# A change to a kernel

A Trainium2 kernel in Tile for eight cores. Each change is traced through the code before it is run; then its result is given, and at the end why.

## The inputs

From the reference program:

~~~python
kernel_name = 'mk_cond_seq_d1_seqx_r2_18eb6f'
_drawn_inputs = setup_float32
def setup_float32(seed: int=0):
    np.random.seed(seed)
    _w = jnp.asarray
    def _rec_inputs():
        import jax
        import jax.numpy as jnp
        _rk = jax.random.key(0)
        x = -0.0003929 + 0.9999 * jax.random.normal(jax.random.fold_in(_rk, 1), (8, 512, 512), jnp.float32)
        _lenS = 512 - jax.random.randint(jax.random.fold_in(_rk, 7), (8,), 0, max(1, 512 // 4) + 1, jnp.int32)
        _lenS2 = 512 - jax.random.randint(jax.random.fold_in(_rk, 8), (8,), 0, max(1, 512 // 4) + 1, jnp.int32)
        cond_256 = -0.0209273 + 1.04763 * jax.random.normal(jax.random.fold_in(_rk, 11), (8, 128), jnp.float32)
        return (x, cond_256)
    x, cond_256 = _rec_inputs()
    def _L0_cond_setup():
        import jax, jax.numpy as jnp
        import numpy as np
        EPS = 1e-06
        def act_quant(x):
            scale = 127.0 / jnp.clip(jnp.max(jnp.abs(x), axis=-1, keepdims=True), 1e-05, None)
            return jnp.clip(jnp.round(x * scale), -128.0, 127.0) / scale
        def weight_quant(w):
            scale = 1.0 / jnp.clip(jnp.mean(jnp.abs(w)), 1e-05, None)
            return jnp.clip(jnp.round(w * scale), -1.0, 1.0) / scale
        key = jax.random.key(0)
        k0, k1, k2, k3, k4 = jax.random.split(key, 5)
        B, S, D, FF, C = (4, 2048, 512, 2048, 128)
        return {'x': jax.random.normal(k0, (B, S, D), jnp.float32), 'cond': jax.random.normal(k1, (B, C), jnp.float32), 'norm_w': jax.random.normal(k2, (D, C), jnp.float32) * 0.02, 'up_w': jax.random.normal(k3, (2 * FF, D), jnp.float32) * 0.02, 'down_w': jax.random.normal(k4, (D, FF), jnp.float32) * 0.02}
    _L0_cond_all = _L0_cond_setup()
    _L0_cond_in = {k: v for k, v in _L0_cond_all.items() if k in ('norm_w', 'up_w', 'down_w')}
    del _L0_cond_all
    return {'x': x, 'cond_256': cond_256, 'L0_cond_norm_w': _L0_cond_in['norm_w'], 'L0_cond_up_w': _L0_cond_in['up_w'], 'L0_cond_down_w': _L0_cond_in['down_w']}
def setup_float32(seed=0):
    import zlib
    import numpy as np
    out = dict(_drawn_inputs(seed))
    spreads = {}
    factors = {}
    for name, (base, spread) in spreads.items():
        noise = np.random.default_rng([zlib.crc32(name.encode()), seed]).standard_normal(out[name].shape)
        drawn = base * np.exp(spread * noise) if base else spread * noise
        out[name] = jnp.asarray(drawn.astype(out[name].dtype))
    for name, factor in factors.items():
        out[name] = (out[name] * factor).astype(out[name].dtype)
    return out
def setup_inputs():
    return {k: jnp.asarray(v).astype(jnp.bfloat16) for k, v in setup_float32(0).items()}
~~~

## The kernel

This version passes the check below.

~~~python
from concourse import bass, mybir
from concourse.masks import make_identity
ACT = mybir.ActivationFunctionType
OP = mybir.AluOpType
AX = mybir.AxisListType
ENG = mybir.EngineType
BF16 = mybir.dt.bfloat16
FP16 = mybir.dt.float16
FP32 = mybir.dt.float32
I16 = mybir.dt.int16
ALL = ("core_a", "core_b", "hbm")
P = 128
NT = 4
KT = 4
MAGIC = 1536.0
def input_shard_spec():
    return {
        "x": (ALL, None, None),
        "cond_256": (ALL, None),
        "L0_cond_up_w": (ALL, None),
        "L0_cond_down_w": (None, ALL),
    }
def kernel(tc, ins, outs):
    nc = tc.nc
    x, cond = ins["x"], ins["cond_256"]
    nw, up, down = ins["L0_cond_norm_w"], ins["L0_cond_up_w"], ins["L0_cond_down_w"]
    out = outs[0]
    groups = [list(range(8))]
    engines = {ENG.PE, ENG.DVE, ENG.Activation, ENG.Pool, ENG.SP}
    with (
        tc.sbuf_pool(name="const", bufs=1) as cp,
        tc.sbuf_pool(name="work", bufs=3) as wp,
        tc.psum_pool(name="ps", bufs=2) as pp,
    ):
        up0a = cp.tile([P, 8, 2, 128], BF16, name="up0a")
        up0b = cp.tile([P, 8, 2, 128], BF16, name="up0b")
        upT = [None] + [cp.tile([P, 8, KT, 128], BF16, name=f"upT{i}") for i in range(1, 4)]
        dnT = cp.tile([P, 8, 2, 512], FP16, name="dnT")
        stat = cp.tile([P, 8], FP32, name="stat")
        pieces = [(0, 0, 512), (1, 0, 512), (2, 0, 512), (3, 0, 256), (3, 256, 256)]
        yg = [cp.tile([P, 8, w], BF16, name=f"yg{i}") for i, (_, _, w) in enumerate(pieces)]
        with (
            tc.collective(
                replica_groups=groups,
                shared_outs=[t[:] for t in (up0a, up0b, *upT[1:], dnT, stat, *yg)],
                sems=7 + len(pieces),
            ) as cc,
            tc.manual_schedule(engines=engines),
        ):
            s_up, s_up0b = cc.sems[0:4], cc.sems[4]
            s_stat, s_dn, s_y = cc.sems[5], cc.sems[6], cc.sems[7:]
            def bcast(dst, src, sem):
                inc = cc.remote_dma_broadcast_einops(
                    dst, src, remote_sem=sem, repeat="R p f -> S p R f"
                )
                trig = cc.last_trigger
                cc.wait_inc(sem, inc, acquire=[dst])
                return trig
            x_sb = cp.tile([P, NT, 512], BF16, name="x_sb")
            up_sb = cp.tile([P, 4, 512], BF16, name="up_sb")
            dn_sb = cp.tile([P, 4, 256], BF16, name="dn_sb")
            nw_sb = cp.tile([P, KT, 128], BF16, name="nw_sb")
            cond_sb = cp.tile([P, 128], BF16, name="cond_sb")
            upr = up[:, :].rearrange("(f p) d -> p f d", p=P)
            xr = x[0].rearrange("(g p) d -> p g d", p=P)
            nc.sync.dma_start(out=up_sb[:, 0:1], in_=upr[:, 0:1])
            nc.scalar.dma_start(out=x_sb[:, 0:1], in_=xr[:, 0:1])
            nc.sync.dma_start(out=cond_sb[:], in_=cond[0:1, :].to_broadcast([P, 128]))
            nc.scalar.dma_start(out=nw_sb[:], in_=nw[:, :].rearrange("(p k) c -> p k c", k=KT))
            nc.sync.dma_start(out=x_sb[:, 1:2], in_=xr[:, 1:2])
            nc.sync.dma_start(out=up_sb[:, 1:2], in_=upr[:, 1:2])
            nc.sync.dma_start(out=up_sb[:, 2:3], in_=upr[:, 2:3])
            warm = cp.tile([P, 512], BF16, name="warm")
            nc.vector.memset(warm[:], 0.5)
            ident = cp.tile([P, P], BF16, name="ident")
            make_identity(nc, ident[:])
            ident_h = cp.tile([P, P], FP16, name="ident_h")
            nc.vector.tensor_copy(ident_h[:], ident[:])
            ident_f = cp.tile([P, P], FP32, name="ident_f")
            nc.vector.tensor_copy(ident_f[:], ident[:])
            ones = cp.tile([P, P], FP32, name="ones")
            nc.vector.memset(ones[:], 1.0)
            def warmup(n):
                wt = pp.tile([P, 512], FP32, name="po")
                for i in range(n):
                    nc.tensor.matmul(wt[:], warm[:, 0:128], warm[:], start=True, stop=True)
            eps = cp.tile([P, 1], FP32, name="eps")
            nc.vector.memset(eps[:], 1e-6)
            pre = cp.tile([P, 1], FP32, name="pre")
            nc.scalar.activation(pre[:], eps[:], ACT.Sqrt)
            upk = up_sb[:].rearrange("p f (c k) -> p f k c", k=KT)
            mine = [cp.tile([P, KT, 128], BF16, name=f"mineU{f}") for f in range(4)]
            tps = [None] * 4
            def up_transpose(f):
                tps[f] = pp.tile([P, KT, 128], BF16, name="tp")
                for k in range(KT):
                    nc.tensor.transpose(tps[f][:, k], upk[:, f, k], ident[:])
            def up_send(f, eng, sem, k0=0, k1=KT, dst=None):
                op = nc.scalar.copy if eng is nc.scalar else nc.vector.tensor_copy
                ev = op(mine[f][:, k0:k1], tps[f][:, k0:k1])
                dst = upT[f] if dst is None else dst
                bcast(
                    dst[:].rearrange("p r k c -> p r (k c)"),
                    mine[f][:, k0:k1].rearrange("p k c -> p (k c)"),
                    sem,
                )
                return ev
            def after(dma, ev):
                tc.add_manual_dep(
                    dma.ins, ev.ins.name,
                    mybir.DependencyInfo(mybir.DependencyClass.Sync, mybir.DependencyReason.DATA),
                    reason="leave the DMA engines to the weight broadcasts",
                )
            ss = cp.tile([P, NT], FP32, name="ss")
            rstd = cp.tile([P, NT], FP32, name="rstd")
            cs = cp.tile([P, KT], FP32, name="cs")
            hT = cp.tile([P, KT, NT, 128], BF16, name="hT")
            def ssq(g):
                sq = wp.tile([P, 512], BF16, name="sq")
                nc.scalar.activation(sq[:], x_sb[:, g], ACT.Square, accum_out=ss[:, g:g + 1])
            neg_half = cp.tile([P, 2], FP32, name="neg_half")
            nc.vector.memset(neg_half[:], -0.5)
            rms = cp.tile([P, NT], FP32, name="rms")
            xns = [None] * NT
            def rstd_act(g):
                sl = slice(g, g + 1)
                nc.scalar.activation(rms[:, sl], ss[:, sl], ACT.Sqrt, bias=eps[:], scale=1.0 / 512)
                nc.vector.reciprocal(rstd[:, sl], rms[:, sl])
            def rstd_pool(sl):
                nc.vector.tensor_scalar(rms[:, sl], ss[:, sl], 1.0 / 512, 1e-6, OP.mult, OP.add)
                nc.gpsimd.tensor_tensor(rstd[:, sl], rms[:, sl], neg_half[:], OP.pow)
            def xnorm(g):
                xns[g] = wp.tile([P, 512], BF16, name="xn")
                nc.vector.tensor_scalar(xns[g][:], x_sb[:, g], rstd[:, g:g + 1], None, OP.mult)
            def col_scale(k):
                junk = wp.tile([P, 128], FP32, name="junk")
                nc.vector.tensor_tensor_reduce(
                    out=junk[:], in0=nw_sb[:, k], in1=cond_sb[:], op0=OP.mult, op1=OP.add,
                    scale=1.0, scalar=1.0, accum_out=cs[:, k:k + 1],
                )
            xts = [None] * NT
            def x_transpose(g):
                xts[g] = pp.tile([P, KT, 128], BF16, name="tp")
                xk = xns[g][:].rearrange("p (c k) -> p k c", k=KT)
                for k in range(KT):
                    nc.tensor.transpose(xts[g][:, k], xk[:, k], ident[:])
            def x_evac(g, k0=0, k1=KT):
                nc.vector.tensor_tensor(
                    hT[:, k0:k1, g], xts[g][:, k0:k1],
                    cs[:, k0:k1].unsqueeze(2).to_broadcast([P, k1 - k0, 128]), OP.mult
                )
            warmup(4)
            up_transpose(0)
            up_send(0, nc.vector, s_up[0], 0, 2, up0a)
            up_send(0, nc.vector, s_up0b, 2, 4, up0b)
            ssq(0)
            warmup(3)
            col_scale(0)
            col_scale(1)
            rstd_act(0)
            xnorm(0)
            col_scale(2)
            col_scale(3)
            x_transpose(0)
            x_evac(0, 0, 2)
            x_evac(0, 2, 4)
            ssq(1)
            rstd_act(1)
            xnorm(1)
            up_transpose(1)
            ev1 = up_send(1, nc.scalar, s_up[1])
            nc.scalar.activation(pre[:], eps[:], ACT.Gelu)
            after(nc.sync.dma_start(out=up_sb[:, 3:4], in_=upr[:, 3:4]), ev1)
            asum = cp.tile([P, 1], FP32, name="asum")
            junk2 = cp.tile([P, 1024], BF16, name="junk2")
            def dn_abs():
                nc.scalar.activation(
                    junk2[:], dn_sb[:].rearrange("p f c -> p (f c)"), ACT.Abs, accum_out=asum[:]
                )
                bcast(stat[:].rearrange("p (r f) -> p r f", f=1), asum[:], s_stat)
            mean = cp.tile([P, 1], FP32, name="mean")
            dq = cp.tile([P, 1024], FP16, name="dq")
            mineD = cp.tile([P, 2, 512], FP16, name="mineD")
            tot1 = cp.tile([P, 1], FP32, name="tot1")
            wsc = cp.tile([P, 1], FP32, name="wsc")
            pms = []
            def dn_total():
                nc.vector.tensor_reduce(out=tot1[:], in_=stat[:], axis=AX.X, op=OP.add)
            def dn_mean():
                pms.append(pp.tile([P, 1], FP32, name="tp"))
                nc.tensor.matmul(pms[0][:], ones[:], tot1[:], start=True, stop=True)
            def dn_quant():
                nc.vector.tensor_scalar(mean[:], pms[0][:], 1.0 / (512 * 2048), 1e-5, OP.mult, OP.max)
                nc.vector.reciprocal(wsc[:], mean[:])
                nc.vector.tensor_scalar(
                    dq[:], dn_sb[:].rearrange("p f c -> p (f c)"), wsc[:], MAGIC, OP.mult, OP.add
                )
                nc.vector.tensor_scalar(dq[:], dq[:], MAGIC + 1, MAGIC - 1, OP.min, OP.max)
            pts = [None] * 2
            def dn_transpose(f):
                pts[f] = pp.tile([P, KT, 128], FP16, name="tp")
                for d in range(4):
                    nc.tensor.transpose(
                        pts[f][:, d], dq[:, d * 256 + f * 128: d * 256 + f * 128 + 128], ident_h[:]
                    )
            def dn_evac(f):
                nc.vector.tensor_scalar(
                    mineD[:, f], pts[f][:].rearrange("p k c -> p (k c)"), -MAGIC, None, OP.add
                )
            def dn_send():
                bcast(
                    dnT[:].rearrange("p r f c -> p r (f c)"),
                    mineD[:].rearrange("p f c -> p (f c)"),
                    s_dn,
                )
            hbuf = [cp.tile([P, 16, 128], BF16, name=f"h{g}") for g in range(NT)]
            qbuf = [cp.tile([P, 16, 128], BF16, name=f"q{g}") for g in range(NT)]
            amax = [cp.tile([P, 512], BF16, name=f"amax{g}") for g in range(NT)]
            def wup(j, r, k):
                if j:
                    return upT[j][:, r, k]
                return up0a[:, r, k] if k < 2 else up0b[:, r, k - 2]
            def up_half(g, j, r0, t, k0=0, k1=KT):
                for r in range(4):
                    for k in range(k0, k1):
                        nc.tensor.matmul(
                            t[:, r], wup(j, r0 + r, k), hT[:, k, g],
                            start=(r == 0 and k == 0), stop=(r == 3 and k == KT - 1),
                        )
            def gated(g, j, gp, vp, mid=None):
                ge = wp.tile([P, 512], FP32, name="ge")
                nc.scalar.activation(ge[:], gp[:].rearrange("p r c -> p (r c)"), ACT.Gelu)
                if mid is not None:
                    mid()
                hq = hbuf[g][:].rearrange("p (r f) c -> p r f c", f=4)[:, :, j]
                nc.vector.tensor_tensor(
                    hq, vp[:], ge[:].rearrange("p (r c) -> p r c", r=4), OP.mult
                )
                am = amax[g]
                ab = am if j == 0 else wp.tile([P, 512], BF16, name="ab")
                nc.vector.tensor_scalar(
                    ab[:].rearrange("p (r c) -> p r c", r=4).bitcast(I16),
                    hq.bitcast(I16), 0x7FFF, None, OP.bitwise_and,
                )
                if j:
                    nc.vector.tensor_tensor(am[:], am[:], ab[:], OP.max)
            def up_tiles():
                return [pp.tile([P, 4, 128], FP32, name=n) for n in ("gp", "vp")]
            def seq(*fs):
                return lambda: [f() for f in fs]
            def up_quad(g, j, pe=None, mid=None):
                gp, vp = up_tiles()
                up_half(g, j, 4, gp)
                if pe is not None:
                    pe()
                up_half(g, j, 0, vp)
                gated(g, j, gp, vp, mid)
            def up_first():
                t0, t1 = up_tiles(), up_tiles()
                up_half(0, 0, 4, t0[0], 0, 2)
                up_half(0, 0, 0, t0[1], 0, 2)
                x_transpose(1)
                x_evac(1)
                up_half(0, 0, 4, t0[0], 2, 4)
                up_half(0, 0, 0, t0[1], 2, 4)
                gated(0, 0, *t0)
                up_transpose(2)
                ev2 = up_send(2, nc.scalar, s_up[2])
                after(nc.sync.dma_start(out=x_sb[:, 2:4], in_=xr[:, 2:4]), ev2)
                nc.sync.dma_start(out=dn_sb[:], in_=down[:, :].rearrange("(f p) d -> p f d", p=P))
                up_half(1, 0, 4, t1[0])
                up_half(1, 0, 0, t1[1])
                gated(1, 0, *t1)
            cdeq = [cp.tile([P, 1], FP32, name=f"cdeq{g}") for g in range(NT)]
            scol = [cp.tile([P, 1], FP32, name=f"scol{g}") for g in range(NT)]
            sbc = [cp.tile([P, 128], FP32, name=f"sbc{g}") for g in range(NT)]
            a1s = [cp.tile([P, 128], BF16, name=f"a1_{g}") for g in range(NT)]
            def fold(g):
                am = amax[g]
                nc.vector.tensor_tensor(am[:, 0:256], am[:, 0:256], am[:, 256:512], OP.max)
                nc.vector.tensor_tensor(a1s[g][:], am[:, 0:128], am[:, 128:256], OP.max)
            cts = [None] * NT
            def col_transpose(g):
                cts[g] = pp.tile([P, 128], BF16, name="tp")
                nc.tensor.transpose(cts[g][:], a1s[g][:], ident[:])
            def col(g):
                a2 = wp.tile([P, 1], FP32, name="a2")
                nc.vector.tensor_reduce(out=a2[:], in_=cts[g][:], axis=AX.X, op=OP.max)
                a3 = wp.tile([P, 1], FP32, name="a3")
                nc.vector.tensor_scalar(a3[:], a2[:], 1e-5, 1.0 / 127.0, OP.max, OP.mult)
                nc.vector.reciprocal(scol[g][:], a3[:])
                nc.vector.tensor_scalar(cdeq[g][:], a3[:], mean[:], None, OP.mult)
            def scale_bc(g):
                t = pp.tile([P, 128], FP32, name="tp")
                nc.tensor.transpose(t[:], scol[g][:].to_broadcast([P, 128]), ident_f[:])
                nc.scalar.copy(sbc[g][:], t[:])
            qis = {}
            def quant(g, j):
                qis[g, j] = wp.tile([P, 4, 128], I16, name="qi")
                nc.vector.tensor_tensor(
                    qis[g, j][:], hbuf[g][:, 4 * j:4 * j + 4],
                    sbc[g][:].unsqueeze(1).to_broadcast([P, 4, 128]), OP.mult,
                )
            def conv(g, j, eng=None):
                op = nc.vector.tensor_copy if eng is nc.vector else nc.scalar.copy
                op(qbuf[g][:, 4 * j:4 * j + 4], qis[g, j][:])
            pos = {}
            def down_mm(g, i0, i1, c0=0, w=512):
                if i0 == 0:
                    pos[g, c0] = pp.tile([P, 512], FP32, name="po")
                po = pos[g, c0]
                for i in range(i0, i1):
                    nc.tensor.matmul(
                        po[:, 0:w], qbuf[g][:, i], dnT[:, i // 2, i % 2, c0:c0 + w],
                        start=(i == 0), stop=(i == 15),
                    )
            def finish(n):
                g, c0, w = pieces[n]
                y = cp.tile([P, w], BF16, name=f"y{n}")
                nc.vector.scalar_tensor_tensor(
                    y[:], pos[g, c0][:, 0:w], cdeq[g][:], x_sb[:, g, c0:c0 + w], OP.mult, OP.add
                )
                bcast(yg[n][:], y[:], s_y[n])
                nc.sync.dma_start(
                    out=out[:, g * 128:(g + 1) * 128, c0:c0 + w].rearrange("r p d -> p r d"),
                    in_=yg[n][:],
                )
            up_first()
            up_quad(0, 1)
            up_quad(1, 1, pe=lambda: up_transpose(3))
            up_send(3, nc.scalar, s_up[3])
            up_quad(0, 2)
            ssq(2)
            ssq(3)
            rstd_pool(slice(2, 4))
            dn_abs()
            up_quad(1, 2)
            xnorm(2)
            xnorm(3)
            up_quad(0, 3, pe=lambda: x_transpose(2), mid=lambda: x_evac(2))
            dn_total()
            fold(0)
            dn_mean()
            dn_quant()
            up_quad(1, 3, pe=lambda: x_transpose(3), mid=lambda: x_evac(3))
            fold(1)
            dn_transpose(0)
            dn_evac(0)
            dn_transpose(1)
            dn_evac(1)
            dn_send()
            up_quad(2, 0, pe=seq(lambda: col_transpose(0), lambda: col_transpose(1)),
                    mid=seq(lambda: col(0), lambda: col(1)))
            up_quad(2, 1, pe=seq(lambda: scale_bc(0), lambda: scale_bc(1)))
            quant(0, 0)
            up_quad(2, 2)
            conv(0, 0)
            quant(0, 1)
            quant(0, 2)
            up_quad(2, 3)
            conv(0, 1)
            conv(0, 2)
            fold(2)
            quant(0, 3)
            up_quad(3, 0)
            conv(0, 3)
            quant(1, 0)
            down_mm(0, 0, 4)
            col_transpose(2)
            down_mm(0, 4, 12)
            conv(1, 0)
            col(2)
            quant(1, 1)
            conv(1, 1)
            scale_bc(2)
            down_mm(0, 12, 16)
            quant(1, 2)
            conv(1, 2)
            quant(1, 3)
            conv(1, 3)
            finish(0)
            up_quad(3, 1)
            quant(2, 0)
            conv(2, 0)
            quant(2, 1)
            conv(2, 1)
            down_mm(1, 0, 16)
            finish(1)
            up_quad(3, 2)
            quant(2, 2)
            up_quad(3, 3)
            conv(2, 2)
            fold(3)
            quant(2, 3)
            conv(2, 3)
            down_mm(2, 0, 6)
            col_transpose(3)
            col(3)
            down_mm(2, 6, 11)
            scale_bc(3)
            down_mm(2, 11, 16)
            quant(3, 0)
            conv(3, 0)
            quant(3, 1)
            conv(3, 1)
            finish(2)
            quant(3, 2)
            conv(3, 2)
            quant(3, 3)
            conv(3, 3, nc.vector)
            down_mm(3, 0, 16, 0, 256)
            finish(3)
            down_mm(3, 0, 16, 256, 256)
            finish(4)
~~~

## The check

Each version is built for the chip and then run in the instruction-level simulator with its race detector on. The run must end, and the outputs must be finite and agree with the reference within bounds. A version can fail by a data race, a semaphore race, a deadlock, NaN or inf, wrong values, a read of memory that it has not written, or a refusal by the build. The simulator fills memory that was never written with NaN and refuses most reads of bytes that still belong to an earlier tile. Tile gives a tile its slot at its first write; tiles of one tag take their slots in the order in which the code first writes them, while other ready work may be reordered; a deadlock over slots is found when the kernel is built.

## Change 1, to the kernel above

~~~diff
--- before.py
+++ after.py
@@ -1,4 +1,5 @@
 from concourse import bass, mybir
+from concourse.libnrt import ArmIdentity, get_dma_mask_from_physical
 from concourse.masks import make_identity
 ACT = mybir.ActivationFunctionType
 OP = mybir.AluOpType
@@ -13,6 +14,17 @@
 NT = 4
 KT = 4
 MAGIC = 1536.0
+ARMS = 512
+def chip_of(arm):
+    first = int(arm) - int(arm) % 8
+    return [ArmIdentity(first + i, n=ARMS) for i in range(8)]
+def root_of(arm):
+    (root,) = [core for core in chip_of(arm) if core.logical % 8 == 0]
+    return root
+def engine_mask(arm, root):
+    return get_dma_mask_from_physical(int(arm) % 128, int(root) % 128)
+def arrivals(root):
+    return sum(engine_mask(core, root).bit_count() for core in chip_of(root))
 def input_shard_spec():
     return {
         "x": (ALL, None, None),
@@ -314,17 +326,31 @@
                         po[:, 0:w], qbuf[g][:, i], dnT[:, i // 2, i % 2, c0:c0 + w],
                         start=(i == 0), stop=(i == 15),
                     )
+            ys = {}
             def finish(n):
                 g, c0, w = pieces[n]
                 y = cp.tile([P, w], BF16, name=f"y{n}")
                 nc.vector.scalar_tensor_tensor(
                     y[:], pos[g, c0][:, 0:w], cdeq[g][:], x_sb[:, g, c0:c0 + w], OP.mult, OP.add
                 )
-                bcast(yg[n][:], y[:], s_y[n])
-                nc.sync.dma_start(
-                    out=out[:, g * 128:(g + 1) * 128, c0:c0 + w].rearrange("r p d -> p r d"),
-                    in_=yg[n][:],
-                )
+                ys[n] = y
+            def collect():
+                for arm in tc.SwitchCoreId([ENG.Pool], n=ARMS):
+                    rank = arm.logical % 8
+                    root = root_of(arm)
+                    for n in range(len(pieces)):
+                        cc.remote_dma(
+                            yg[n][:, rank], ys[n][:], remote_sem=s_y[n],
+                            pid=root.pa.pnc, routing_id=root.pa.rid,
+                            dma_engine_mask=engine_mask(arm, root),
+                        )
+                        if rank == 0:
+                            cc.wait_inc(s_y[n], arrivals(root), acquire=[yg[n][:]])
+                for n, (g, c0, w) in enumerate(pieces):
+                    nc.sync.dma_start(
+                        out=out[:, g * 128:(g + 1) * 128, c0:c0 + w].rearrange("r p d -> p r d"),
+                        in_=yg[n][:],
+                    )
             up_first()
             up_quad(0, 1)
             up_quad(1, 1, pe=lambda: up_transpose(3))
@@ -412,3 +438,4 @@
             finish(3)
             down_mm(3, 0, 16, 256, 256)
             finish(4)
+            collect()
~~~

### Trace

1. The hunks in order.
 - Imports: `ArmIdentity` and `get_dma_mask_from_physical` are added. No buffer is touched.
 - Helpers: `ARMS = 512`, `chip_of`, `root_of`, `engine_mask`, `arrivals`. This is host arithmetic only.
 - `finish(n)`: the `bcast(yg[n][:], y[:], s_y[n])` and the store to `out` go; `ys[n] = y` comes. It touches `y0..y4`, `yg0..yg4` and `s_y[0..4]`.
 - `collect()`: a Pool switch over 512 arms with `cc.remote_dma` into `yg[n][:, rank]`, a wait on `s_y[n]` when `rank == 0`, then five stores on the sync queue.
 - The last hunk calls `collect()` after `finish(4)`.

2. The helpers, by hand. Arm 0 gives `first = 0` and arms 0 to 7. Arm 13 gives `13 - 5 = 8` and arms 8 to 15. Arm 511 gives 504 to 511. `(root,) = [...]` unpacks exactly one core if the logical numbers of an aligned group of eight cover each residue once. A logical numbering that permutes cores inside a chip keeps that true. `ArmIdentity` itself is not printed, so its mapping is taken as the names say. `int(arm) % 128` reduces to the 128 cores of a node (16 chips of 8), which agrees with the hierarchy.

3. `finish`. Trip n=0: g=0, c0=0, w=512, and y0 is [128, 512] BF16, written by `scalar_tensor_tensor` from `pos[0, 0]`. Trip n=3: `pos[3, 0][:, 0:256]`. Trip n=4: `pos[3, 256]`, w=256. The PSUM reads and the `po` order are unchanged. Could a later `y` overwrite an earlier one before its send, now that all sends come at the end? The names are `y0` to `y4` in a pool with `bufs=1`, so each has a slot of its own, and no new tile is allocated. The sources survive until `collect()`.

4. Sends, as the switch runs them. On rank 0, n=0: `yg[0][:, 0]` is [128, 512], and `ys[0][:]` is [128, 512]. On rank 3, n=2, the target is `yg[2][:, 3]`, [128, 512]. On rank 7, n=4, it is `yg[4][:, 7]`, [128, 256] from a [128, 256] source. Shapes agree, and the eight targets of one piece are disjoint columns. No two senders write the same bytes of the root. BF16 goes to BF16, so no cast is asked for.

5. Who is the destination? `pid=root.pa.pnc, routing_id=root.pa.rid` names the root in every arm. Eight slices of `yg[n]` therefore land on rank 0, and none is addressed to ranks 1 to 7. The removed `bcast` was the only other writer of `yg`: `dst` was `yg[n][:]` with the pattern `S p R f`, filling all eight slices on each core. No other printed line writes `yg`. This decides what the stores may read, and step 8 takes it up.

6. The semaphore count on the root. `cc.wait_inc(s_y[n], arrivals(root), ...)` waits for the sum over eight cores of the bits in each sender's mask. The Trainium skill says that each participating engine's last descriptor adds one and that only the full count means all data landed. Summing the masks means that the root waits for every engine of every sender, provided that `remote_dma` posts one increment per mask bit; its body is not printed. Every piece has its own semaphore, so an early arrival for n=1 cannot fill the wait for n=0. Could the same `wait_inc` in 64 root arms accumulate a host-side target? Those lines are not printed, so it is left open.

7. Could the root's waits close a circle? Rank 0 sends piece 0, waits on `s_y[0]`, then sends piece 1. Ranks 1 to 7 have no `wait_inc` in their arms: they send 0, 1, 2, 3, 4 once `ys[n]` is written. Nothing that they need comes from the root's later pieces, since weights, `stat` and `dnT` are exchanged before `finish`. The root's Pool queue stalls only until its peers have sent, so there is no cycle. The waits that went with the removed block, on `s_y` in ranks 1 to 7, have no peers' increments there either, so those waits leave nothing hanging on those cores.

8. The stores. They stand outside the `for arm` loop and have no test of rank:
 `for n, (g, c0, w) in enumerate(pieces): nc.sync.dma_start(out=..., in_=yg[n][:])`.
 - On rank 0, n=0: the read covers [128, 8, 512], all eight slices written by the sends. The wait with `acquire=[yg[n][:]]` precedes it on Pool, and the dependency on that tile carries to sync. `out[:, 0:128, 0:512]` rearranged to p r d is [128, 8, 512], which matches.
 - On rank 3, n=0: the same read covers [128, 8, 512] of its own `yg0`. What wrote it? Rank 3's own send goes to the root's `yg[0][:, 3]`, not to its local memory. No peer addresses rank 3. No memset touches `yg`. All eight slices are unwritten.
 - On rank 7, n=4: [128, 8, 256] of `yg4`, likewise unwritten.
 So seven of eight cores read never-written SBUF and copy it into their `out`. The simulator holds NaN there. The bytes belong to no earlier tile, since `const` has one slot per name and `yg0..4` are declared in `shared_outs`.

9. Does anything spare those cores? Only Pool is in the switch list, `[ENG.Pool]`, so the sync queue is unaffected by the arm taken. `out` is indexed over all eight sequences by each core, as in the removed store, so every core's copy is meant to be complete. Whether the comparison looks at all copies or only at rank 0's is not printed. If only rank 0's is compared and the simulator lets a plain copy of unwritten bytes through, the version could pass. The check as worded counts a read of unwritten memory as a failure by itself.

10. Remaining places. The Trainium skill warns about transposing DMAs beside remote writes; no printed DMA transposes, so the warning does not bite. Instruction volume grows by 512 × 5 sends on Pool, but no space limit for code is printed. The sends on Pool follow the Pool broadcasts, and their targets differ.

11. Weighing. The root's path looks sound if the mask count equals the increments. The certain defect is on ranks 1 to 7: `in_=yg[n][:]` reads tiles that nobody fills on those cores, on every schedule. It should be met at their first store, as a read of unwritten memory, with NaN in their outputs as its consequence. The forecast is a failure by that read; the main doubt is whether those cores' copies are examined at all.

Verdict before the run: it reads memory that it has not written, or goes out of bounds (chance of passing: 33 in 100).

### Result

The version read memory that it had not written, or went out of bounds.

~~~text
concourse.bass_interp.WorkerFailure: Worker process crashed during simulation: 3 (exit code 1), 4 (exit code 1), 5 (exit code 1), 6 (exit code 1), 7 (exit code 1), 8 (exit code 1)
Worker 3 raised RuntimeError: Attempt to read data for sbuf tensor yg0_110 (id: 13) accessed memory that's uninitialized
(The other workers' errors are in this exception's `raised`, and on stderr.)
~~~

## Trying a fix

Steps 5 and 8 found it: worker 3 (exit code 1) reports uninitialized sbuf tensor `yg0_110` (id: 13), the first tile stored by a core that no send addresses. The repair keeps the gather and has the root relay each gathered piece, so the unconditional stores read filled tiles.

~~~diff
--- before.py
+++ after.py
@@ -347,4 +347,15 @@
                         if rank == 0:
                             cc.wait_inc(s_y[n], arrivals(root), acquire=[yg[n][:]])
+                            for core in chip_of(arm):
+                                if core.logical % 8 != 0:
+                                    cc.remote_dma(
+                                        yg[n][:], yg[n][:], remote_sem=s_y[n],
+                                        pid=core.pa.pnc, routing_id=core.pa.rid,
+                                        dma_engine_mask=engine_mask(root, core),
+                                    )
+                        else:
+                            cc.wait_inc(
+                                s_y[n], engine_mask(root, arm).bit_count(), acquire=[yg[n][:]]
+                            )
                 for n, (g, c0, w) in enumerate(pieces):
                     nc.sync.dma_start(
~~~

Each relay reads `yg[n]` after the root's full count, and each peer's stores wait for the relay's count, so all eight slices are filled everywhere. The arms announce different totals, which the join levels. The risks are that `remote_dma` may not post one increment per mask bit, that 35 relays per root arm may exceed an unprinted limit, and that the first run ended before testing these counts. Success is somewhat more likely than not. Chance of passing: 57 in 100.

The patched version passed the check.

The pass shows that all eight cores' stores now read filled tiles, and that the gather and relay counts hold in the simulator; the patched version was not run on a chip. It does not show whether the check compares every core's `out`. The patch cures the fault and keeps the gather. It gives up a destination at rank 0 alone: peers receive every piece too, after the root has all of it.

## Why change 1 failed

Rule, from the check: a core's `dma_start` may not read SBUF that nothing wrote there. A wait announced in one arm supplies order, not data: after the join the other arms' count is only padded up. Before the change, `bcast(yg[n][:], y[:], s_y[n])` protected the stores by filling all eight slices on each core. On a chip ranks 1 to 7 would copy stale bytes to `out`; whether that harms the result is unclear.

The trace in hindsight. The forecast was right, by the true cause: steps 5 and 8 decided it.

Step 7 is false in "Rank 0 sends piece 0, waits on `s_y[0]`, then sends piece 1" and "The root's Pool queue stalls": `wait_inc` here executes nothing and holds no engine. Step 8's "precedes it on Pool" is false likewise; the store itself waits. Step 11's "with NaN in their outputs" is false of the run: the read was refused first.

Step 8's seven cores follow from the code; the message lists six workers, and why a seventh is absent is not shown.

Step 9's doubt is half settled: the simulator does not let the copy through. Whether all cores' copies are compared stays open, because the patched version fills `yg` on every core. Step 6's doubt about totals is closed: the 64 root arms do not add up, since a dependent after the join waits for the largest count over the arms and one inside an arm for that arm's own. Steps 2 and 6 rested on unprinted bodies; the patched version uses the same helpers.

To carry over. When an all-core broadcast becomes a gather to one root, check that each later read of the gathered tile either runs only on the root, or reads bytes that some write has filled on that core, such as a relay from the root that the read waits for; a wait announced in one arm puts no data on the other cores.
